# Start-up of the conditional MLP kernel: when the sync queue issues its second batch of loads, and extra warm-up matmuls on the tensor engine

A Trainium2 kernel in raw Bass, reviewed for correctness before it was run.

## The reference

~~~python
import numpy as np
import jax
import jax.numpy as jnp
def _softmax(x, axis=-1):
    return jax.nn.softmax(x, axis=axis)
def _gelu(x):
    return jax.nn.gelu(x, approximate=True)
def _silu(x):
    return jax.nn.silu(x)
def _sigmoid(x):
    return jax.nn.sigmoid(x)
def _layernorm(x, axis=-1, eps=1e-05):
    m = jnp.mean(x, axis=axis, keepdims=True)
    v = jnp.var(x, axis=axis, keepdims=True)
    return (x - m) / jnp.sqrt(v + eps)
def _scatter_add(tgt, idx, src, axis=0):
    return tgt.at[idx].add(src)
def _segment_sum(src, seg, n):
    return jax.ops.segment_sum(src, seg, n)
kernel_name = 'mk_cond_resid_d1_seqx_r4_2056f0'
def setup_inputs(seed: int=0):
    np.random.seed(seed)
    _w = jnp.asarray
    def _rec_inputs():
        import jax
        import jax.numpy as jnp
        _rk = jax.random.key(seed)
        x = -0.000125 + 0.9999 * jax.random.normal(jax.random.fold_in(_rk, 1), (32, 256, 256), jnp.float32)
        _lenS = 256 - jax.random.randint(jax.random.fold_in(_rk, 7), (32,), 0, max(1, 256 // 4) + 1, jnp.int32)
        _lenS2 = 256 - jax.random.randint(jax.random.fold_in(_rk, 8), (32,), 0, max(1, 256 // 4) + 1, jnp.int32)
        itok_B_0_15 = jax.random.randint(jax.random.fold_in(_rk, 11), (32,), 0, 16, jnp.int32)
        return (x, itok_B_0_15)
    x, itok_B_0_15 = _rec_inputs()
    def _L0_cond_setup():
        import jax, jax.numpy as jnp
        import numpy as np
        B, N, DIM = (32, 256, 256)
        HID = 1024
        PART = 64
        OUT = 256
        SHARED = OUT - PART
        E = 16
        key = jax.random.key(seed)
        ks = jax.random.split(key, 8)
        s = 0.02
        return {'x': jax.random.normal(ks[0], (B, N, DIM), dtype=jnp.float32), 'indices': jax.random.randint(ks[1], (B,), 0, E, dtype=jnp.int64), 'fc1_w': jax.random.normal(ks[2], (HID, DIM), dtype=jnp.float32) * s, 'fc1_b': jnp.zeros((HID,), dtype=jnp.float32), 'fc2_w': jax.random.normal(ks[3], (SHARED, HID), dtype=jnp.float32) * s, 'fc2_b': jnp.zeros((SHARED,), dtype=jnp.float32), 'experts_w': jax.random.normal(ks[4], (E, PART, HID), dtype=jnp.float32) * s, 'experts_b': jnp.zeros((E, PART), dtype=jnp.float32)}
    _L0_cond_all = _L0_cond_setup()
    _L0_cond_in = {k: v for k, v in _L0_cond_all.items() if k in ('fc1_w', 'fc1_b', 'fc2_w', 'fc2_b', 'experts_w', 'experts_b')}
    del _L0_cond_all
    return {'x': x, 'itok_B_0_15': itok_B_0_15, 'L0_cond_fc1_w': _L0_cond_in['fc1_w'], 'L0_cond_fc1_b': _L0_cond_in['fc1_b'], 'L0_cond_fc2_w': _L0_cond_in['fc2_w'], 'L0_cond_fc2_b': _L0_cond_in['fc2_b'], 'L0_cond_experts_w': _L0_cond_in['experts_w'], 'L0_cond_experts_b': _L0_cond_in['experts_b']}
def reference(x, itok_B_0_15, L0_cond_fc1_w, L0_cond_fc1_b, L0_cond_fc2_w, L0_cond_fc2_b, L0_cond_experts_w, L0_cond_experts_b):
    import jax
    import jax.numpy as jnp
    def _L0_cond_ref(x, indices, fc1_w, fc1_b, fc2_w, fc2_b, experts_w, experts_b):
        import jax, jax.numpy as jnp
        import numpy as np
        B, N, DIM = (32, 256, 256)
        HID = 1024
        PART = 64
        OUT = 256
        SHARED = OUT - PART
        E = 16
        h = jax.nn.gelu(jnp.einsum('bnd,hd->bnh', x, fc1_w) + fc1_b, approximate=False)
        shared = jnp.einsum('bnh,sh->bns', h, fc2_w) + fc2_b
        We = experts_w[indices]
        be = experts_b[indices]
        expert_x = jnp.einsum('bnh,bph->bnp', h, We) + be[:, None, :]
        return jnp.concatenate([shared, expert_x], axis=-1)
    x = x + _L0_cond_ref(x, itok_B_0_15, L0_cond_fc1_w, L0_cond_fc1_b, L0_cond_fc2_w, L0_cond_fc2_b, L0_cond_experts_w, L0_cond_experts_b)
    return x
_drawn_inputs = setup_inputs
def setup_inputs(seed=0):
    import zlib
    import numpy as np
    out = dict(_drawn_inputs(seed))
    spreads = {'L0_cond_fc1_b': (0.0, 0.1), 'L0_cond_fc2_b': (0.0, 0.1), 'L0_cond_experts_b': (0.0, 0.1)}
    factors = {}
    for name, (base, spread) in spreads.items():
        noise = np.random.default_rng([zlib.crc32(name.encode()), seed]).standard_normal(out[name].shape)
        drawn = base * np.exp(spread * noise) if base else spread * noise
        out[name] = jnp.asarray(drawn.astype(out[name].dtype))
    for name, factor in factors.items():
        out[name] = (out[name] * factor).astype(out[name].dtype)
    return out
~~~

## The kernel before

This version passed the check below.

Parts that the change does not touch are left out, as marked.

~~~python
from contextlib import ExitStack
import concourse.bass as bass
from concourse import mybir
FP32 = mybir.dt.float32
FP32R = mybir.dt.float32r
BF16 = mybir.dt.bfloat16
ALU = mybir.AluOpType
ACT = mybir.ActivationFunctionType
HI, LO = 0, 1
A, B = 0, 1
def cond_mlp_residual(nc, x, index, fc1_w, fc1_b, fc2_w, fc2_b, experts_w, experts_b, out):
    P = 128
    ROWS, SEQ, DIM = x.shape
    HID = fc1_w.shape[0]
    SHARED = fc2_w.shape[0]
    E, PART = experts_w.shape[0], experts_w.shape[1]
    OUT = SHARED + PART
    R = 2
    T = SEQ // P
    TILES = R * T
    TOK = TILES * P
    BLOCKS = ROWS // R
    D = DIM // P
    K = HID // P
    HALF = K // 2
    GROUPS = 2
    PLAIN = 2
    PAIRS = K // 2
    BANK = 512
    GELUS = 4
    SLOTS = 6
    WARM = 12
    W_A11, W_A12, W_A22, W_S1, W_S2, W_S3, W_S4, W_A21 = range(8)
    X_B11, X_B21, X_B22, X_T1, X_T2, X_T3, X_T4 = range(7)
    S_ORDER = (0, 1, 3, 2)
    BANK_A, BANK_B, BANK_C = (0, 1), 2, 3
    S = 32
    Q = P // S
    XJ = DIM // Q
    HJ = HID // Q
    PA = PART // S
    SA = SHARED // S
    M = TOK // S
    x_blocks = x.rearrange("(n b) (t p) d -> n p (b t) d", b=R, p=P)
    out_blocks = out.rearrange("(n b) (t p) d -> n p (b t) d", b=R, p=P)
    x_pieces = x.rearrange("(n b) (m r) (q j) -> n q r (b m) j", b=R, r=S, q=Q)
    w1_halves = fc1_w.rearrange("(q h p) d -> h p q d", q=Q, p=P)
    w1_pieces = fc1_w.rearrange("(m r) (q j) -> q r m j", r=S, q=Q)
    w2_v = fc2_w.rearrange("(a r) (q j) -> q r a j", r=S, q=Q)
    ctx = ExitStack()
    with ctx:
        def sbuf(name, shape, dtype=FP32):
            return ctx.enter_context(nc.sbuf_tensor(name, shape, dtype))
        def psum(name, shape):
            return ctx.enter_context(nc.psum_tensor(name, shape, FP32))
        def sem(name):
            return ctx.enter_context(nc.semaphore(name))
        w1t = sbuf("w1t", [P, 8, 2, HALF * P], FP32R)
        w2t = sbuf("w2t", [P, 2, K, PART + SHARED + PART], FP32R)
        xt = sbuf("xt", [P, 2, 7, 2, SEQ], FP32R)
        ht = sbuf("ht", [P, SLOTS, 2, 2, TOK], FP32R)
        gelu = sbuf("gelu", [P, GELUS, 2, TOK])
        work = sbuf("work", [P, 4096])
        b_rows = sbuf("b_rows", [P, BANK])
        w1_in = sbuf("w1_in", [P, K, DIM])
        w2_piece = sbuf("w2_piece", [P, SA, HJ])
        resid = sbuf("resid", [P, 2, TILES, DIM])
        pieces = sbuf("pieces", [P, 4, M * XJ])
        bias = sbuf("bias", [P, SHARED])
        e_bias = sbuf("e_bias", [P, 2, R, PART])
        ident = sbuf("ident", [P, P])
        warm_in = sbuf("warm_in", [P, P])
        b1_in = sbuf("b1_in", [K, P])
        b1 = sbuf("b1", [P, K])
        index_sb = sbuf("index_sb", [1, ROWS], mybir.dt.int32)
        upper = work[:, 0:1024].rearrange("p (j t) -> p j t", j=2)
        s1 = work[:, 1024:1536].rearrange("p (j t) -> p j t", j=2)
        s5 = work[:, 1536:2048].rearrange("p (j t) -> p j t", j=2)
        c22 = work[:, 2048:2560].rearrange("p (j t) -> p j t", j=2)
        v_sum = work[:, 2560:3072].rearrange("p (j t) -> p j t", j=2)
        t_sum = work[:, 3072:4096].rearrange("p (o t) -> p o t", o=4)
        w1_piece = work[:, 0:2048].rearrange("p (q k j) -> p q k j", q=Q, k=K)
        s_in = w1_in.rearrange("p k d -> p (k d)").rearrange("p (s q i c) -> p s q i c", s=4, q=Q, c=S)
        x_slot, e_slot = (2, 0), (1, 3)
        fc1_ps = psum("fc1_ps", [P, 4, BANK])
        acc_ps = psum("acc_ps", [P, 2, BANK])
        tr_ps = psum("tr_ps", [P, 2, BANK])
        xt_plain = [xt[:, n, 0:4, :, :].rearrange("p (d v) h t -> p d v (h t)", d=D)
                    for n in range(PLAIN)]
        xt0 = xt_plain[0]
        x0_loaded = [sem(f"x0_loaded{b}") for b in range(R)]
        x_loaded = [sem(f"x_loaded{n}") for n in range(2)]
        xp_loaded = [sem(f"xp_loaded{n}") for n in range(2)]
        e_loaded = [sem(f"e_loaded{n}") for n in range(2)]
        be_loaded = [sem(f"be_loaded{n}") for n in range(2)]
        stored = [sem(f"stored{n}") for n in range(2)]
        w1_loaded = [sem(f"w1_loaded{n}") for n in range(2)]
        w1p_loaded = sem("w1p_loaded")
        w2_loaded = sem("w2_loaded")
        b1_loaded = sem("b1_loaded")
        b2_loaded = sem("b2_loaded")
        index_loaded = sem("index_loaded")
        ident_zeroed = sem("ident_zeroed")
        ident_ready = sem("ident_ready")
        gelu_loaded = sem("gelu_loaded")
        x0_tr = sem("x0_tr")
        w1_tr = sem("w1_tr")
        b1_tr = sem("b1_tr")
        conv_filled = sem("conv_filled")
        p1_filled = sem("p1_filled")
        p2_filled = sem("p2_filled")
        p5_filled = sem("p5_filled")
        p6_filled = sem("p6_filled")
        p3_filled = sem("p3_filled")
        p7_filled = sem("p7_filled")
        p4_filled = sem("p4_filled")
        fc2_done = sem("fc2_done")
        tile_filled = sem("tile_filled")
        x0_hi = sem("x0_hi")
        x1_hi = sem("x1_hi")
        w1_hi = sem("w1_hi")
        s_hi = sem("s_hi")
        w2_hi = sem("w2_hi")
        e_hi = sem("e_hi")
        xb_hi = sem("xb_hi")
        xt_hi = sem("xt_hi")
        conv_gelu = sem("conv_gelu")
        s1_copied = sem("s1_copied")
        s5_copied = sem("s5_copied")
        b_copied = sem("b_copied")
        up_gelu = sem("up_gelu")
        c21_gelu = sem("c21_gelu")
        c22_gelu = sem("c22_gelu")
        h_hi = sem("h_hi")
        warm_ready = sem("warm_ready")
        b1_ready = sem("b1_ready")
        x0_lo = sem("x0_lo")
        x1_lo = sem("x1_lo")
        w1_lo = sem("w1_lo")
        s_sq = sem("s_sq")
        s_lo = sem("s_lo")
        plain_lo = sem("plain_lo")
        w2_sq = sem("w2_sq")
        w2_lo = sem("w2_lo")
        e_sq = sem("e_sq")
        e_lo = sem("e_lo")
        x_sq = sem("x_sq")
        t_added = sem("t_added")
        xb_lo = sem("xb_lo")
        c11_added = sem("c11_added")
        v_added = sem("v_added")
        c12_added = sem("c12_added")
        c22_added = sem("c22_added")
        drained = sem("drained")
        s_added = sem("s_added")
        h_lo = sem("h_lo")
        xt_lo = sem("xt_lo")
        resid_ready = sem("resid_ready")
        def group(n, g):
            return GROUPS * (n - PLAIN) + g
        def pair_at(t, half):
            return PAIRS * PLAIN + 2 * t + half
        def wait_h_lo(engine, q):
            if PAIRS <= q < PAIRS + 2:
                engine.wait_ge(plain_lo, q - PAIRS + 1)
            else:
                engine.wait_ge(h_lo, q + 1 if q < PAIRS else q - 1)
        def chunk_of(q, j):
            return 2 * (q % PAIRS) + j
        def s_bank(s):
            return (S_ORDER.index(s) + 1) % 2
        def additions(b):
            return 2 - b
        def drained_at(n, b, t):
            if n == 0:
                return 2 + b
            per_tile = 1 if n == LAST and b == 1 else 2 * additions(b)
            return 3 + 12 * (n - 1) + 8 * b + per_tile * (t + 1)
        def fc2_end(n, b, r):
            if n == 0:
                return r + 1
            late = (2 if b == 0 else -1) if n == LAST and r >= 2 else 0
            return PAIRS + R * PAIRS * (n - 1) + PAIRS * b + r + late + 1
        def tile_at(n, b):
            return 1 if n == 0 else R * (n - 1) + b + 2
        def acc_bank(n, b, t):
            return fc1_ps[:, BANK_B + t, :] if n == LAST and b == 0 else acc_ps[:, t, :]
        def fc2_columns(b):
            return slice(b * PART, b * PART + OUT)
        def expert_columns(v, b):
            return w2t[:, v, :, b * OUT:b * OUT + PART]
        def both_columns(v, half):
            return w2t[:, v, half * HALF:(half + 1) * HALF, :]\
                .rearrange("p k (s c) -> p s k c", c=PART)[:, 0:1 + OUT // PART:OUT // PART]
        def both_rows(half):
            return tr_ps[:, half, :].rearrange("p (k b c) -> p b k c", k=HALF, b=R)
        LAST = BLOCKS - 1
        LAST_T = group(LAST, GROUPS - 1)
        def feature_chunk(rows, d):
            return rows.rearrange("p (c d) -> p d c", d=D)[:, d, :]
        def bank(i):
            return fc1_ps[:, i, :].rearrange("p (j t) -> p j t", j=2)
        def load_w1(queue, half):
            queue.dma_start(w1_in[:, half * HALF:(half + 1) * HALF, :], w1_halves[half])\
                .then_inc(w1_loaded[half], 16)
        def w1_ps(half, d):
            return acc_ps[:, d, :] if half == 0 else fc1_ps[:, 2 + d, :]
        def x0_row(v, b):
            return xt0[:, :, v, b * SEQ:(b + 1) * SEQ]
        def x0_bank(b):
            return tr_ps[:, b, :].rearrange("p (d t) -> p d t", d=D)
        block = ctx.enter_context(nc.Block())
        @block.sync
        def _(sp):
            def load_experts(n):
                par = n % 2
                numbers = [sp.value_load(index_sb[0:1, R * n + b:R * n + b + 1],
                                         min_val=0, max_val=E - 1) for b in range(R)]
                dst = pieces[:, e_slot[par], :].rearrange("p (a j) -> p a j", j=HJ)
                for b, e in enumerate(numbers):
                    rows = experts_w[bass.ds(e, 1), :, :].rearrange(
                        "o (a r) (q j) -> q r (o a) j", r=S, q=Q)
                    for q in range(Q):
                        sp.dma_start(dst[S * q:S * (q + 1), PA * b:PA * (b + 1), :], rows[q])\
                            .then_inc(e_loaded[par], 16)
                return numbers
            def load_expert_bias(n, numbers):
                par = n % 2
                for b, e in enumerate(numbers):
                    sp.dma_start(e_bias[:, par, b, :],
                                 experts_b[bass.ds(e, 1), :].to_broadcast([P, PART]))\
                        .then_inc(be_loaded[par], 16)
            def load_x(n):
                sp.dma_start(resid[:, n % 2, :, :], x_blocks[n]).then_inc(x_loaded[n % 2], 16)
            def load_x_pieces(n):
                dst = pieces[:, x_slot[n % 2], :].rearrange("p (m j) -> p m j", m=M)
                for q in range(Q):
                    sp.dma_start(dst[S * q:S * (q + 1), :, :], x_pieces[n][q])\
                        .then_inc(xp_loaded[n % 2], 16)
            def store(n, b):
                sp.wait_ge(drained, drained_at(n, b, T - 1))
                ts = slice(b * T, (b + 1) * T)
                sp.dma_start(out_blocks[n][:, ts, :], resid[:, n % 2, ts, :])\
                    .then_inc(stored[n % 2], 16)
            def load_w1_pieces():
                for q in range(Q):
                    sp.dma_start(w1_piece[S * q:S * (q + 1), :, :, :]
                                 .rearrange("p q k j -> p (q k) j"), w1_pieces[q])\
                        .then_inc(w1p_loaded, 16)
            def load_x0(b):
                ts = slice(b * T, (b + 1) * T)
                sp.dma_start(resid[:, 0, ts, :], x_blocks[0][:, ts, :]).then_inc(x0_loaded[b], 16)
            load_x0(0)
            sp.wait_ge(x0_loaded[0], 16)
            load_x0(1)
            load_w1(sp, 1)
            for q in range(Q):
                sp.dma_start(w2_piece[S * q:S * (q + 1), :, :], w2_v[q]).then_inc(w2_loaded, 16)
            sp.wait_ge(index_loaded, 16)
            numbers = load_experts(0)
            load_x_pieces(1)
            load_expert_bias(0, numbers)
            load_x_pieces(2)
            numbers = load_experts(1)
            load_w1_pieces()
            sp.dma_start(bias[:, :], fc2_b.rearrange("(o n) -> o n", o=1).to_broadcast([P, SHARED]))\
                .then_inc(b2_loaded, 16)
            load_expert_bias(1, numbers)
            load_x(1)
            sp.wait_ge(x_sq, D)
            load_x_pieces(3)
            sp.wait_ge(e_sq, R)
            numbers = load_experts(2)
            sp.wait_ge(x_sq, 2 * D)
            load_x_pieces(4)
            sp.wait_ge(resid_ready, 4)
            load_expert_bias(2, numbers)
            store(0, 0)
            for n in range(PLAIN, BLOCKS):
                if n + 3 <= LAST:
                    sp.wait_ge(x_sq, D * (n + 1))
                    load_x_pieces(n + 3)
                store(n - 2, 1)
                sp.wait_ge(stored[n % 2], 16 * R * (n // 2))
                load_x(n)
                if n + 1 <= LAST:
                    sp.wait_ge(e_sq, R * n)
                    numbers = load_experts(n + 1)
                    sp.wait_ge(resid_ready, 4 * n)
                    load_expert_bias(n + 1, numbers)
                store(n - 1, 0)
            store(LAST - 1, 1)
            store(LAST, 0)
            for t in range(T):
                sp.wait_ge(drained, drained_at(LAST, 1, t))
                sp.dma_start(out_blocks[LAST][:, T + t, :], resid[:, LAST % 2, T + t, :])\
                    .then_inc(stored[LAST % 2], 16)
            for par in range(2):
                sp.wait_ge(stored[par], 16 * (R * (BLOCKS // 2) + (par == LAST % 2)))
        @block.gpsimd
        def _(pool):
            def residual(n, b):
                par = n % 2
                if n == 0:
                    pool.wait_ge(x0_loaded[b], 16)
                    pool.wait_ge(x0_tr, R)
                else:
                    pool.wait_ge(x_loaded[par], 16 * ((n + 1) // 2))
                pool.wait_ge(b2_loaded, 16)
                pool.wait_ge(be_loaded[par], 16 * R * (n // 2 + 1))
                rows = resid[:, par, b * T:(b + 1) * T, :]
                nc.gpsimd.tensor_tensor(
                    rows[:, :, 0:SHARED], rows[:, :, 0:SHARED],
                    bias[:, :].unsqueeze(1).to_broadcast([P, T, SHARED]),
                    ALU.add).then_inc(resid_ready, 1)
                nc.gpsimd.tensor_tensor(
                    rows[:, :, SHARED:OUT], rows[:, :, SHARED:OUT],
                    e_bias[:, par, b, :].unsqueeze(1).to_broadcast([P, T, PART]),
                    ALU.add).then_inc(resid_ready, 1)
            def pair_lo(q):
                slot = q % SLOTS
                pool.wait_ge(h_hi, q + 1)
                nc.gpsimd.tensor_tensor(
                    ht[:, slot, LO, :, :].rearrange("p k t -> p (k t)"),
                    gelu[:, q % GELUS, :, :].rearrange("p k t -> p (k t)"),
                    ht[:, slot, HI, :, :].rearrange("p k t -> p (k t)").bitcast(FP32),
                    ALU.subtract).then_inc(h_lo, 1)
            def x_sums_lo(n):
                pool.wait_ge(xt_hi, n - 1)
                nc.gpsimd.tensor_tensor(
                    xt[:, n % 2, X_T1:X_T4 + 1, LO, :], t_sum,
                    xt[:, n % 2, X_T1:X_T4 + 1, HI, :].bitcast(FP32),
                    ALU.subtract).then_inc(xt_lo, 1)
            def weight_rows(part, d):
                rows = w1_piece.rearrange("p q (h l i) (c d) -> p l d (q h) i c", h=2, l=2, d=D)
                return rows[:, part, d]
            def made(s):
                return s_in[:, s].rearrange("p q (h i) c -> p (q h) i c", h=2)
            def weight_sum(s, in0, in1, op):
                nc.gpsimd.tensor_tensor(made(s), in0, in1, op).then_inc(s_added, 1)
# ... lines 341 to 376 left out
        def _(act):
# ... lines 378 to 464 left out
            def conv_chunk(c):
# ... lines 466 to 469 left out
                k = chunk_of(q, j)
                nc.scalar.activation(gelu[:, q % GELUS, j, :], fc1_ps[:, c % 4, :],
                                     ACT.Gelu, bias=b1[:, k:k + 1]).then_inc(conv_gelu, 1)
            def conv_high(q):
# ... lines 474 to 485 left out
            def lower_pair(t):
# ... lines 487 to 494 left out
                for j in range(2):
                    k = 4 * (t % 2) + 2 + j
                    nc.scalar.activation(gelu[:, q % GELUS, j, 0:SEQ],
                                         fc1_ps[:, BANK_A[t % 2], j * SEQ:(j + 1) * SEQ],
                                         ACT.Gelu, bias=b1[:, k:k + 1]).then_inc(c21_gelu, 1)
                act.wait_ge(c22_gelu, 2 * t + 2)
# ... lines 501 to 588 left out
        def _(dve):
# ... lines 590 to 784 left out
            dve.wait_ge(b1_tr, 1)
            nc.vector.tensor_copy(b1[:, :], fc1_ps[:, 3, 0:K]).then_inc(b1_ready, 1)
            x0_low(1)
            for d in range(D):
# ... lines 789 to 807 left out
            dve.wait_ge(x1_lo, D)
            for d in range(D):
                x_square(PLAIN, d)
            x_sums_first(PLAIN)
            x_low(PLAIN, 0)
            x_sums_last(PLAIN)
            x_low(PLAIN, 1)
            dve.wait_ge(xb_lo, 2)
            dve.wait_ge(t_added, 4)
            both_experts_square(1, 0)
            plain_low(4)
            s_square(0)
            both_experts_low(1, 0)
            s_low(0)
            dve.wait_ge(e_lo, 3)
            dve.wait_ge(s_lo, 1)
            s_square(1)
            s_square(3)
            plain_low(5)
            s_low(1)
            s_low(3)
            dve.wait_ge(s_lo, 3)
            s_square(2)
            both_experts_square(1, 1)
            s_low(2)
            for b in range(R):
                drain_first(b)
            both_experts_low(1, 1)
            dve.wait_ge(s_lo, 4)
            dve.wait_ge(e_lo, 4)
            for d in range(D):
                x_square(PLAIN + 1, d)
            for n in range(PLAIN, BLOCKS):
                t = group(n, 0)
                if n == PLAIN:
                    add_c11(t)
                else:
                    drain(n - 2, 1)
                if n + 1 <= LAST:
                    x_sums_first(n + 1)
                    x_low(n + 1, 0)
                if n == PLAIN:
                    add_v(t)
                if n + 1 <= LAST:
                    x_sums_last(n + 1)
                    x_low(n + 1, 1)
                if n > PLAIN:
                    add_c11(t)
                    if n + 1 <= LAST:
                        dve.wait_ge(xb_lo, 2 * n)
                        dve.wait_ge(t_added, 4 * n)
                    experts_square(n - 1, 1)
                    add_v(t)
                add_c12(t)
                if n > PLAIN:
                    experts_low(n - 1, 1)
                add_c22(t)
                t = group(n, 1)
                drain(n - 1, 0)
                if n == PLAIN:
                    dve.wait_ge(xb_lo, 2 * n)
                    dve.wait_ge(t_added, 4 * n)
                experts_square(n, 0)
                add_c11(t)
                experts_low(n, 0)
                add_v(t)
                add_c12(t)
                if n + 2 <= LAST:
                    dve.wait_ge(e_lo, R * n + 1)
                    for d in range(D):
                        x_square(n + 2, d)
                add_c22(t)
            drain(LAST - 1, 1)
            experts_square(LAST, 1)
            experts_low(LAST, 1)
            drain(LAST, 0)
            drain_last()
        @block.tensor
        def _(pe):
            def transposes(dst, tiles):
                for c, tile in enumerate(tiles):
                    last = nc.tensor.transpose(dst[:, c * P:(c + 1) * P], tile, ident[:, :])
                return last
            def warm(times):
                bits = warm_in[:, :].bitcast(BF16)
                for _ in range(times):
                    nc.tensor.matmul(fc1_ps[:, 2, 0:2 * P], bits[:, 0:P], bits,
                                     start=True, stop=True)
            def x0_banks(b):
                pe.wait_ge(x0_loaded[b], 16)
                transposes(tr_ps[:, b, :], [feature_chunk(resid[:, 0, b * T + t, :], d)
                                            for d in range(D) for t in range(T)]).then_inc(x0_tr, 1)
            def w1_bank(half, d):
                dst = w1_ps(half, d).rearrange("p (k q c) -> p q k c", q=Q, c=S)
                for q in range(Q):
                    last = nc.tensor.transpose(
                        dst[:, q], feature_chunk(w1_in[:, half * HALF + q, :], d), ident[:, :])
                return last
            def conv_operand(j, d, v):
                m = 2 * (j // 4) + j % 2
                slot = ((W_A11, W_A12), (W_A21, W_A22))[j // 2 % 2][d]
                return w1t[:, slot, v, m * P:(m + 1) * P]
            def conv_chunk(c):
                k = chunk_of(c // 2, c % 2)
                if 2 <= c < 4:
                    pe.wait_ge(w1_lo, c + 1)
                if c >= 4:
                    pe.wait_ge(conv_gelu, c - 3)
                terms = [(d, w, v) for d in range(D) for w, v in ((HI, HI), (HI, LO), (LO, HI))]
                for at, (d, w, v) in enumerate(terms):
                    last = nc.tensor.matmul(fc1_ps[:, c % 4, :], conv_operand(k, d, w),
                                            xt_plain[c // K][:, d, v, :],
                                            start=(at == 0), stop=(at == len(terms) - 1))
                last.then_inc(conv_filled, 1)
            def first(c, b, d, w, v):
                return nc.tensor.matmul(fc1_ps[:, c, b * SEQ:(b + 1) * SEQ], conv_operand(c, d, w),
                                        xt0[:, d, v, b * SEQ:(b + 1) * SEQ],
                                        start=(b == 0 and d == 0 and w == v), stop=True,
                                        skip_group_check=True)
            def product(n, g, dst, w, o, fresh):
                for j in range(2):
                    ms = slice((2 * g + j) * P, (2 * g + j + 1) * P)
                    for at, (wv, xv) in enumerate(((HI, HI), (HI, LO), (LO, HI))):
                        last = nc.tensor.matmul(
                            fc1_ps[:, dst, j * SEQ:(j + 1) * SEQ], w1t[:, w, wv, ms],
                            xt[:, n % 2, o, xv, :], start=(fresh and j == 0 and at == 0),
                            stop=True, skip_group_check=True)
                return last
            def product4(t):
                n, g = t // 2 + PLAIN, t % 2
                pe.wait_ge(c22_added, t + 1)
                product(n, g, BANK_A[t % 2], W_A22, X_T4, False).then_inc(p4_filled, 1)
            def fc2_first(r, first, count):
                for u in range(first, first + count):
                    t, j = u // 2, u % 2
                    b = t // T
                    k = chunk_of(r, j)
                    if u == 0:
                        wait_h_lo(pe, r)
                        if r % 2 == 0:
                            pe.wait_ge(e_lo, r // 2 + 1)
                        if r == 0:
                            pe.wait_ge(w2_lo, 4)
                    ts = slice(t * P, (t + 1) * P)
                    dst = acc_ps[:, b, (t % T) * OUT:(t % T + 1) * OUT]
                    for at, (v, w) in enumerate(((HI, HI), (HI, LO), (LO, HI))):
                        last = nc.tensor.matmul(
                            dst, ht[:, r, v, j, ts], w2t[:, w, k, fc2_columns(b)],
                            start=(r == 0 and u % (2 * T) == 0 and at == 0), stop=True,
                            skip_group_check=True)
                    if u == 7:
                        last.then_inc(fc2_done, 1)
                    elif r == PAIRS - 1 and u == 3:
                        last.then_inc(tile_filled, 1)
            def fc2(n, b, r):
                q = PAIRS * n + r
                wait_h_lo(pe, q)
                if n == 1 and b == 0 and r % 2 == 0:
                    pe.wait_ge(e_lo, 3 + r // 2)
                elif n > 1 and r == 0:
                    pe.wait_ge(e_lo, R * n + b + 1)
                for u in range(2 * T):
                    j, t = u // T, u % T
                    k = chunk_of(q, j)
                    if r == 0 and j == 0 and not (n == LAST and b == 0):
                        if b == 1 and n == LAST:
                            pe.wait_ge(drained, drained_at(n - 1, 1, t))
                        elif n == 1 and b == 0:
                            pe.wait_ge(drained, drained_at(0, t, 0))
                        else:
                            pe.wait_ge(drained, drained_at(n - (1 - b), 1 - b, t))
                    ts = slice((b * T + t) * P, (b * T + t + 1) * P)
                    acc = acc_bank(n, b, t)
                    nc.tensor.matmul(acc.rearrange("p (v o) -> p v o", v=2),
                                     ht[:, q % SLOTS, HI, j, ts], w2t[:, :, k, fc2_columns(b)],
                                     start=(k == 0), stop=True, skip_group_check=True)
                    last = nc.tensor.matmul(acc[:, OUT:2 * OUT],
                                            ht[:, q % SLOTS, LO, j, ts],
                                            w2t[:, HI, k, fc2_columns(b)],
                                            start=False, stop=True, skip_group_check=True)
                    if u == 3:
                        last.then_inc(fc2_done, 1)
                    elif r == PAIRS - 1 and u == 2:
                        last.then_inc(tile_filled, 1)
            def fc2_last(t, r):
                q = PAIRS * LAST + r
                wait_h_lo(pe, q)
                if r == 0:
                    pe.wait_ge(e_lo, R * LAST + 2)
                    pe.wait_ge(drained, drained_at(LAST - 1, 1, t))
                ts = slice((T + t) * P, (T + t + 1) * P)
                for j in range(2):
                    k = chunk_of(q, j)
                    for v, w in ((HI, HI), (HI, LO), (LO, HI)):
                        last = nc.tensor.matmul(acc_ps[:, t, 0:OUT], ht[:, q % SLOTS, v, j, ts],
                                                w2t[:, w, k, fc2_columns(1)],
                                                start=(k == 0 and v == HI and w == HI), stop=True,
                                                skip_group_check=True)
                if t == T - 1 and r != 2:
                    last.then_inc(fc2_done, 1)
                elif r == PAIRS - 1:
                    last.then_inc(tile_filled, 1)
            pe.wait_ge(warm_ready, 1)
            warm(WARM)
            pe.wait_ge(ident_ready, 1)
            x0_banks(0)
            pe.wait_ge(w1_loaded[0], 16)
            for d in range(D):
                w1_bank(0, d).then_inc(w1_tr, 1)
            x0_banks(1)
            pe.wait_ge(b1_loaded, 16)
            nc.tensor.transpose(fc1_ps[:, 3, 0:K], b1_in[:, :], ident[0:K, 0:K]).then_inc(b1_tr, 1)
            pe.wait_ge(x0_hi, 1)
            for d in range(D):
                pe.wait_ge(w1_hi, d + 1)
                for c in range(2):
                    first(c, 0, d, HI, HI)
                pe.wait_ge(x0_lo, 1)
                for c in range(2):
                    first(c, 0, d, HI, LO)
            for d in range(D):
                pe.wait_ge(w1_lo, d + 1)
                for c in range(2):
                    first(c, 0, d, LO, HI)
            pe.wait_ge(w1_loaded[1], 16)
            pe.wait_ge(b1_ready, 1)
            for d in range(D):
                w1_bank(1, d).then_inc(w1_tr, 1)
            pe.wait_ge(x0_hi, 2)
            for c in range(2):
                for w, v in ((HI, HI), (LO, HI), (HI, LO)):
                    if v == LO:
                        pe.wait_ge(x0_lo, 2)
                    for d in range(D):
                        last = first(c, 1, d, w, v)
                last.then_inc(conv_filled, 1)
            conv_chunk(2)
            conv_chunk(3)
            pe.wait_ge(w1_lo, 4)
            conv_chunk(4)
            conv_chunk(5)
            conv_chunk(6)
            conv_chunk(7)
            fc2_first(0, 0, 8)
            pe.wait_ge(x1_lo, D)
            conv_chunk(K)
            for at in range(6):
                fc2_first(1 + at // 2, at % 2 * 4, 4)
                conv_chunk(K + 1 + at)
            conv_chunk(2 * K - 1)
            for n in range(PLAIN, BLOCKS):
                for g in range(GROUPS):
                    t = group(n, g)
                    a = BANK_A[t % 2]
                    if t > 0:
                        product4(t - 1)
                    if g == 0:
                        pe.wait_ge(xb_lo, 2 * (n - 1))
                    if t >= 2:
                        pe.wait_ge(c21_gelu, 2 * (t - 1))
                    else:
                        pe.wait_ge(conv_gelu, PLAIN * K - 3 + t)
                    product(n, g, a, W_A11, X_B11, True).then_inc(p1_filled, 1)
                    if t == 0:
                        fc2(n - 1, g, 0)
                    if t > 0:
                        pe.wait_ge(c12_added, t)
                    else:
                        pe.wait_ge(conv_gelu, PLAIN * K)
                    product(n, g, BANK_C, W_A12, X_B21, True).then_inc(p2_filled, 1)
                    if g == 0:
                        pe.wait_ge(xt_lo, n - 1)
                    if t > 0:
                        pe.wait_ge(s5_copied, t)
                    else:
                        pe.wait_ge(s_lo, 1)
                    product(n, g, BANK_B, W_S1, X_T1, True).then_inc(p5_filled, 1)
                    if t > 0:
                        fc2(n - 1, g, 0)
                    pe.wait_ge(s1_copied, t + 1)
                    if t == 0:
                        pe.wait_ge(s_lo, 2)
                    product(n, g, a, W_S2, X_T2, False).then_inc(p6_filled, 1)
                    fc2(n - 1, g, 1)
                    pe.wait_ge(c11_added, t + 1)
                    if t == 0:
                        pe.wait_ge(s_lo, 3)
                    product(n, g, BANK_C, W_S4, X_B22, True).then_inc(p3_filled, 1)
                    fc2(n - 1, g, 2)
                    pe.wait_ge(v_added, t + 1)
                    if t == 0:
                        pe.wait_ge(s_lo, 4)
                    product(n, g, a, W_S3, X_T3, False).then_inc(p7_filled, 1)
# ... lines 1101 to 1114 left out
_INS = ["x", "itok_B_0_15", "L0_cond_fc1_w", "L0_cond_fc1_b", "L0_cond_fc2_w", "L0_cond_fc2_b",
        "L0_cond_experts_w", "L0_cond_experts_b"]
def kernel(**inputs):
# ... lines 1118 to 1122 left out
    for name in _INS:
        a = np.ascontiguousarray(inputs[name])
        arrays[f"in_{name}"] = a
        args.append(nc.dram_tensor(f"in_{name}", a.shape, mybir.dt.from_np(a.dtype),
                                   kind="ExternalInput").ap())
    out = nc.dram_tensor("out", arrays["in_x"].shape, FP32, kind="ExternalOutput").ap()
# ... lines 1129 to 1132 left out
~~~

## The change

The sync queue used to hold back its second batch of loads until the first half of block 0 had landed. It now holds them back only until the tensor engine has finished nine warm-up matmuls, so the first load keeps its head start and the next loads no longer wait out its completion latency. Four more warm-up matmuls follow the first bank of input transposes, so the tensor engine stays busy while the first half of `fc1_w` arrives and its clock stays up.

~~~diff
--- before.py
+++ after.py
@@ -28,9 +28,9 @@
     PAIRS = K // 2
     BANK = 512
     GELUS = 4
     SLOTS = 6
-    WARM = 12
+    WARM, FILL = 12, 4
     W_A11, W_A12, W_A22, W_S1, W_S2, W_S3, W_S4, W_A21 = range(8)
     X_B11, X_B21, X_B22, X_T1, X_T2, X_T3, X_T4 = range(7)
     S_ORDER = (0, 1, 3, 2)
     BANK_A, BANK_B, BANK_C = (0, 1), 2, 3
@@ -132,8 +132,9 @@
         c21_gelu = sem("c21_gelu")
         c22_gelu = sem("c22_gelu")
         h_hi = sem("h_hi")
         warm_ready = sem("warm_ready")
+        warmed = sem("warmed")
         b1_ready = sem("b1_ready")
         x0_lo = sem("x0_lo")
         x1_lo = sem("x1_lo")
         w1_lo = sem("w1_lo")
@@ -250,9 +251,9 @@
             def load_x0(b):
                 ts = slice(b * T, (b + 1) * T)
                 sp.dma_start(resid[:, 0, ts, :], x_blocks[0][:, ts, :]).then_inc(x0_loaded[b], 16)
             load_x0(0)
-            sp.wait_ge(x0_loaded[0], 16)
+            sp.wait_ge(warmed, 1)
             load_x0(1)
             load_w1(sp, 1)
             for q in range(Q):
                 sp.dma_start(w2_piece[S * q:S * (q + 1), :, :], w2_v[q]).then_inc(w2_loaded, 16)
@@ -890,10 +891,11 @@
                 return last
             def warm(times):
                 bits = warm_in[:, :].bitcast(BF16)
                 for _ in range(times):
-                    nc.tensor.matmul(fc1_ps[:, 2, 0:2 * P], bits[:, 0:P], bits,
-                                     start=True, stop=True)
+                    last = nc.tensor.matmul(fc1_ps[:, 2, 0:2 * P], bits[:, 0:P], bits,
+                                            start=True, stop=True)
+                return last
             def x0_banks(b):
                 pe.wait_ge(x0_loaded[b], 16)
                 transposes(tr_ps[:, b, :], [feature_chunk(resid[:, 0, b * T + t, :], d)
                                             for d in range(D) for t in range(T)]).then_inc(x0_tr, 1)
@@ -1007,11 +1009,13 @@
                     last.then_inc(fc2_done, 1)
                 elif r == PAIRS - 1:
                     last.then_inc(tile_filled, 1)
             pe.wait_ge(warm_ready, 1)
-            warm(WARM)
+            warm(WARM - 3).then_inc(warmed, 1)
+            warm(3)
             pe.wait_ge(ident_ready, 1)
             x0_banks(0)
+            warm(FILL)
             pe.wait_ge(w1_loaded[0], 16)
             for d in range(D):
                 w1_bank(0, d).then_inc(w1_tr, 1)
             x0_banks(1)
~~~

## The check

The check is the build for the chip, then a run in the instruction-level simulator with its race detector on. The run must end, and the outputs must be finite and agree with the reference within bounds. The ways it can end:

A. it passes
B. a data race: two accesses to the same memory (SBUF, PSUM or DRAM) that nothing orders, a PSUM bank conflict among them
C. a semaphore race: a wait that different increments can meet, or an increment or clear that is not ordered with a wait and can change what the wait sees
D. deadlock or hang: instructions wait on each other for ever, whether the build finds the cycle, the simulator stops, or the run times out
E. NaN or inf turns up in an output or on the way
F. wrong values: finite, but they differ from the reference by more than the check allows
G. a read of memory that was never written or still holds another tile's data, or an access out of bounds
H. the build refuses the kernel: no space, an operand or instruction that the hardware rules do not allow, or a check of the builder such as low-precision accumulation
I. the chip stops the program with an error

## The review, before the run

The change removes one ordering edge, adds one semaphore and adds four writes to a PSUM bank.

**Lost edge, the riskiest part.** `sp.wait_ge(x0_loaded[0], 16)` ordered every later sync instruction after the landing of `load_x0(0)`. It matters only to code that touches `resid[:, 0, 0:T, :]` and relied on sync's own knowledge.
- The PE waits for itself: `x0_banks` begins with `pe.wait_ge(x0_loaded[b], 16)`.
- GpSimd waits for itself: `residual(0, b)` has `pool.wait_ge(x0_loaded[b], 16)` and `pool.wait_ge(x0_tr, R)`.
- `store(0, 0)` waits on `drained`. The same DMA-written rows pass through `residual`, and sync also waits on `resid_ready` 4 first.
- The next DMA write of parity 0 is `load_x(2)`. It comes after `sp.wait_ge(stored[n % 2], 16 * R * (n // 2))`, which is 32 and needs both stores of block 0.

**Loads now in flight together.**
- `load_x0(0)` writes tiles 0 to 1 of `resid` and `load_x0(1)` writes tiles 2 to 3, so they are disjoint.
- They use separate semaphores, `x0_loaded[0]` and `x0_loaded[1]`. Each gets one increment of 16 and is awaited at 16, so one load cannot satisfy the other's wait.
- `load_w1(sp, 1)` and the `w2_piece` loads have their own destinations and semaphores.
- The old wait carried no knowledge of any compute engine, so no later buffer reuse depended on it that way.

**`warmed`.** It has one increment of 1, on the ninth matmul, and one wait for 1. It sits on the matmul itself, so it is a completion signal. Nothing clears it or counts it again. The kernel declares fewer semaphores than the 256 on the core, of which some are reserved.

**Deadlock.** Sync now waits on the PE, which at that point has waited only for `warm_ready`. `load_x0(0)` is already issued, so PE progress to `x0_banks(0)` needs nothing from sync's second batch. The producer of `warm_ready` is in omitted code. A cycle would need it to depend on a later sync load, which is implausible for filling `warm_in`.

**PSUM bank 2.** `warm(FILL)` writes `fc1_ps[:, 2, 0:256]` after `x0_banks(0)`.
- While it runs, the visible code has ACT and DVE on `tr_ps` (the x0 banks). Half 0 of fc1 goes to `acc_ps` by `w1_ps`, the `b1` transpose goes to bank 3, and `first` writes banks 0 and 1.
- Bank 2 is next written by `w1_bank(1, 0)`, on the same engine. Before that the PE waits on `w1_hi`, whose producers follow `w1_tr` increments issued after the fill matmuls.
- Those four transposes cover all 512 columns, so no warm-up value survives to a reader.
- No accumulation group is open in bank 2, so `start=True` clears nobody's bits. The original twelve warm-up matmuls left the same state.

**Operands and builder.**
- `warm_in` bitcast to BF16 is [128, 256]. Weights are 128 columns and the output is 256 fp32, inside one bank, as before.
- `warm` now returns its last matmul, and every call has a positive count (9, 3, 4), so `last` is bound.
- `warm_in` is its own tensor and no visible code rewrites it.

**Numerics and uninitialised reads.** No value that reaches the output changes. The fill reads only `warm_in`, already guarded by `warm_ready`.

**Least trusted place.** The fill now reads `warm_in` and writes bank 2 later than any warm-up did before. An omitted ACT or DVE instruction that reused either one early would now collide. The declared layout and `w1_ps` give no sign of such a use.

Chances: A 93%, B 2.5%, C 0.8%, D 1.5%, E 0.3%, F 0.6%, G 0.5%, H 0.6%, I 0.2%.

Forecast: A

## The result

The version passed the check. It also gave the right result on a Trainium2 chip.

## An earlier try

An earlier version of this change failed with a semaphore race:

~~~text
SemaphoreRace: SP (I-54) waits for semaphore $100 x0_loaded0 >= 2, which can be met part-way through SP (I-52) (incremented it to 16): on hardware the wait may pass before all of it has landed.
~~~

From that version to this one:

~~~diff
--- before.py
+++ after.py
@@ -127,18 +127,19 @@
         conv_gelu = sem("conv_gelu")
         s1_copied = sem("s1_copied")
         s5_copied = sem("s5_copied")
         b_copied = sem("b_copied")
         up_gelu = sem("up_gelu")
         c21_gelu = sem("c21_gelu")
         c22_gelu = sem("c22_gelu")
         h_hi = sem("h_hi")
         warm_ready = sem("warm_ready")
+        warmed = sem("warmed")
         b1_ready = sem("b1_ready")
         x0_lo = sem("x0_lo")
         x1_lo = sem("x1_lo")
         w1_lo = sem("w1_lo")
         s_sq = sem("s_sq")
         s_lo = sem("s_lo")
         plain_lo = sem("plain_lo")
         w2_sq = sem("w2_sq")
         w2_lo = sem("w2_lo")
@@ -245,19 +246,19 @@
             def load_w1_pieces():
                 for q in range(Q):
                     sp.dma_start(w1_piece[S * q:S * (q + 1), :, :, :]
                                  .rearrange("p q k j -> p (q k) j"), w1_pieces[q])\
                         .then_inc(w1p_loaded, 16)
             def load_x0(b):
                 ts = slice(b * T, (b + 1) * T)
                 sp.dma_start(resid[:, 0, ts, :], x_blocks[0][:, ts, :]).then_inc(x0_loaded[b], 16)
             load_x0(0)
-            sp.wait_ge(x0_loaded[0], 2)
+            sp.wait_ge(warmed, 1)
             load_x0(1)
             load_w1(sp, 1)
             for q in range(Q):
                 sp.dma_start(w2_piece[S * q:S * (q + 1), :, :], w2_v[q]).then_inc(w2_loaded, 16)
             sp.wait_ge(index_loaded, 16)
             numbers = load_experts(0)
             load_x_pieces(1)
             load_expert_bias(0, numbers)
             load_x_pieces(2)
@@ -885,20 +886,21 @@
         @block.tensor
         def _(pe):
             def transposes(dst, tiles):
                 for c, tile in enumerate(tiles):
                     last = nc.tensor.transpose(dst[:, c * P:(c + 1) * P], tile, ident[:, :])
                 return last
             def warm(times):
                 bits = warm_in[:, :].bitcast(BF16)
                 for _ in range(times):
-                    nc.tensor.matmul(fc1_ps[:, 2, 0:2 * P], bits[:, 0:P], bits,
-                                     start=True, stop=True)
+                    last = nc.tensor.matmul(fc1_ps[:, 2, 0:2 * P], bits[:, 0:P], bits,
+                                            start=True, stop=True)
+                return last
             def x0_banks(b):
                 pe.wait_ge(x0_loaded[b], 16)
                 transposes(tr_ps[:, b, :], [feature_chunk(resid[:, 0, b * T + t, :], d)
                                             for d in range(D) for t in range(T)]).then_inc(x0_tr, 1)
             def w1_bank(half, d):
                 dst = w1_ps(half, d).rearrange("p (k q c) -> p q k c", q=Q, c=S)
                 for q in range(Q):
                     last = nc.tensor.transpose(
                         dst[:, q], feature_chunk(w1_in[:, half * HALF + q, :], d), ident[:, :])
@@ -1002,19 +1004,20 @@
                         last = nc.tensor.matmul(acc_ps[:, t, 0:OUT], ht[:, q % SLOTS, v, j, ts],
                                                 w2t[:, w, k, fc2_columns(1)],
                                                 start=(k == 0 and v == HI and w == HI), stop=True,
                                                 skip_group_check=True)
                 if t == T - 1 and r != 2:
                     last.then_inc(fc2_done, 1)
                 elif r == PAIRS - 1:
                     last.then_inc(tile_filled, 1)
             pe.wait_ge(warm_ready, 1)
-            warm(WARM)
+            warm(WARM - 3).then_inc(warmed, 1)
+            warm(3)
             pe.wait_ge(ident_ready, 1)
             x0_banks(0)
             warm(FILL)
             pe.wait_ge(w1_loaded[0], 16)
             for d in range(D):
                 w1_bank(0, d).then_inc(w1_tr, 1)
             x0_banks(1)
             pe.wait_ge(b1_loaded, 16)
             nc.tensor.transpose(fc1_ps[:, 3, 0:K], b1_in[:, :], ident[0:K, 0:K]).then_inc(b1_tr, 1)
~~~

## Which parts matter

Each of these was run through the same check:

- the change without its part at lines 254 to 254 (from `sp.wait_ge(x0_loaded[0], 16)`) of the kernel before: passed the check

## Why

The change removes one ordering edge on the sync queue, adds one semaphore and adds four matmuls into PSUM bank 2. Nothing in the code shown makes any of them unsafe.

**First half of x.** The old `sp.wait_ge(x0_loaded[0], 16)` put all later sync work after the first load. The visible consumers of that half do not depend on it. The tensor engine runs `pe.wait_ge(x0_loaded[b], 16)` in `x0_banks`, and GpSimd runs `pool.wait_ge(x0_loaded[b], 16)` in `residual`. The next load into those rows, `load_x(2)`, follows `sp.wait_ge(stored[n % 2], 16 * R * (n // 2))`, which is 32 and so covers both stores of block 0.

**Two loads in flight.** `load_x0(0)` and `load_x0(1)` may now overlap. They write tiles 0–1 and 2–3 of `resid`, and `x0_loaded` has one semaphore per half, each raised by 16 once and awaited at 16. With a single shared semaphore the change would be unsafe: completions of the second load could help fill the count of 16 that is meant for the first. The old wait would have hidden that. Not run.

**The value waited for.** The earlier try settles this point. It kept a wait on the load's semaphore but lowered it with `sp.wait_ge(x0_loaded[0], 2)`, and the detector refused it: the wait "can be met part-way through SP (I-52) (incremented it to 16)". The wait was there only to delay issue; the visible readers still waited for 16. The wait itself was still a race. The passing version takes its delay from `warm(WARM - 3).then_inc(warmed, 1)`, a single increment of 1 by a matmul at completion, awaited once at 1. That value has no intermediate state.

**Deadlock.** In code order, sync issues `load_x0(0)`, waits for `warmed`, then issues `load_x0(1)`. The tensor engine waits for `warm_ready`, runs nine matmuls and raises `warmed`. Only after that does it wait for the first load, and later, in `x0_banks(1)`, for the second. The increment therefore stands before every visible tensor-engine wait on what sync is holding back. Had it been placed after `x0_banks(1)`, the tensor engine would wait for a load that sync issues only after `warmed`, and neither would move. Not run.

**Bank 2.** `warm(FILL)` writes columns 0–255 of `fc1_ps[:, 2]`. The next visible writer is `w1_bank(1, 0)` on the same engine, later in program order; its four transposes of 128 columns fill all 512. The Trainium skill's PSUM page says PSUM writes of matmuls land in issue order, so no fill value outlives them. A fill placed after `w1_bank(1, 0)` could overwrite weights not yet copied out. Not run.

**What the runs separate.** With the old wait kept and the rest of the change in place, the check passed, so the check finds no fault in the fill matmuls and the new increment without the new wait. The full version passed too, so it finds none in replacing the wait either.

**Not settled.** The producer of `warm_ready` and the readers of the `fc1_w` banks are in omitted lines; the passes speak for them. The earlier try differs from this version only around the wait and the semaphore that replaces it; no run shows whether any value would have come out wrong with the wait at 2. Whether the change saves time is not shown.

## On a chip

This version also gave the right result on a Trainium2 chip, so correctness there rests on that run and not on the simulator alone. The run shown says nothing of speed: whether the four extra matmuls keep the clock up through the wait for `fc1_w` depends, by the Trainium skill's page on the tensor engine and its clock gate, on a free-running activity window, and no timing is shown.

## The review in hindsight

The forecast was right. The deciding step was to treat the removed wait as a lost edge and ask each consumer for its own: it quoted `pe.wait_ge(x0_loaded[b], 16)`, the GpSimd wait, and the `stored` wait of 32 before `load_x(2)`.

It remarked that each half's semaphore gets "one increment of 16 and is awaited at 16". The earlier try also had one semaphore per half, but its sync wait broke the second part: it awaited 2 of the 16. The review also saw that `warmed` has one increment of 1 and one wait for 1, which is why that wait cannot be met part-way.

For bank 2 it named the next writer, showed that it covers all 512 columns, and placed the remaining doubt on omitted ACT or DVE code. The runs bear that out. No real flaw stands out.

## What to carry to other kernels

When a wait on a DMA is removed or replaced, list every consumer of that buffer and find its own wait, then check that the transfers which may now overlap share no destination, and no semaphore on which a wait asks for less than the total of their increments. Do not use part of a DMA's count of 16 as a timer: the check refuses a wait that can be met part-way, even where the wait seems to guard no data. To delay issue, wait on a compute instruction's single increment, and check that nothing the increment depends on, on its own engine or through another, awaits what the delayed queue is holding back.
